# A change to a kernel

A Trainium2 kernel in raw Bass. Each change is traced through the code before it is run; then its result is given, and at the end why.

## The kernel

This version passes the check below. Parts that the changes do not touch are left out, as marked.

~~~python
from contextlib import ExitStack, contextmanager
import concourse.bass as bass
from concourse import mybir
P = 128
N, D = 3125, 64
E = 100000
R = 32
H = 5
HD = H * D
DE = 128
NB = N // 125
NR = P * NB
J = 784
EP = P * J
BIG = 1.0e38
WHOLE = 1.5 * 2.0 ** 23
# ... lines 17 to 22 stand in the diff
ALU = mybir.AluOpType
ACT = mybir.ActivationFunctionType
X = mybir.AxisListType.X
class Chain:
    def __init__(self, eng, sem):
        self.eng, self.sem, self.n, self.turn = eng, sem, 0, None
    def count(self):
        return self.n if self.turn is None else self.turn + self.n
    def mark(self, ins):
        self.n += 1
        ins.then_inc(self.sem, 1)
        return self.count()
    def wait(self, at=None):
        self.eng.wait_ge(self.sem, self.count() if at is None else at)
    def link(self, ins):
        self.mark(ins)
        self.wait()
    def begin(self, i, each):
        self.before, self.each, self.turn = self.n, each, i * each
    def end(self, turns):
        assert self.n - self.before == self.each, (self.n - self.before, self.each)
        self.n = self.before + self.each * turns
        self.turn = None
class Space:
    used = {}
    def __init__(self, nc, ctx):
        self.nc, self.ctx, self.sems = nc, ctx, []
    def sb(self, name, shape, dt=f32):
        return self.ctx.enter_context(self.nc.sbuf_tensor(self.own(name), shape, dt))
    def ps(self, name, shape, dt=f32):
        return self.ctx.enter_context(self.nc.psum_tensor(self.own(name), shape, dt))
    def sem(self, name):
        self.sems.append(self.ctx.enter_context(self.nc.semaphore(self.own(name))))
        return self.sems[-1]
    def pool_sem(self, g, n):
        self.sems.append(g.pool_sems[n])
        return g.pool_sems[n]
    def own(self, name):
        used = Space.used
        used[name] = used.get(name, 0) + 1
        return name if used[name] == 1 else f"{name}_{used[name]}"
@contextmanager
def phase(nc):
# ... lines 66 to 70 left out
            def _(pool):
                pool.dma_reset()
                for sem in s.sems:
                    pool.sem_clear(sem)
def setup(nc, g, a):
    g.srcI, g.dstI = g.sb("srcI", [P, J], i32), g.sb("dstI", [P, J], i32)
    g.hpS, g.hpD = g.sb("hpS", [P, J], i32), g.sb("hpD", [P, J], i32)
    g.cont, g.isend, g.notend = g.sb("cont", [P, J]), g.sb("isend", [P, J]), g.sb("notend", [P, J])
    g.Lm, g.Rm = g.sb("Lm", [P, J]), g.sb("Rm", [P, J])
    g.x = g.sb("x", [P, NB, D])
    g.ident = g.sb("ident", [P, P])
    g.contLrow, g.contRrow = g.sb("contLrow", [P, P]), g.sb("contRrow", [P, P])
    g.dinv, g.has, g.nothas = g.sb("dinv", [P, NB]), g.sb("has", [P, NB]), g.sb("nothas", [P, NB])
    g.idxEnd, g.idxCar = g.sb("idxEnd", [P, NB], i32), g.sb("idxCar", [P, NB], i32)
    g.idxStart, g.row0 = g.sb("idxStart", [P, NB], i32), g.sb("row0", [P, 1], i32)
    with phase(nc) as s:
        etI = s.sb("etI", [P, J], i32)
        edge_rows = s.sb("edge_rows", [P, 2], i32)
        dstF = s.sb("dstF", [P, J])
# ... lines 90 to 92 left out
        iotaI = s.sb("iotaI", [P, P], i32)
# ... lines 94 to 96 left out
        ones = s.sb("ones", [P, P])
        lower = s.sb("lower", [P, P])
        diag = s.sb("diag", [P, 2, P])
# ... lines 100 to 102 left out
        cols = s.sb("cols", [P, 2, 2, K])
# ... lines 104 to 107 left out
        loaded = s.sem("loaded")
        cleared = s.sem("cleared")
        made = s.sem("made")
        dve = s.sem("dve")
        hot = [s.sem(f"hot{k}") for k in range(2)]
        counted = [s.sem(f"counted{k}") for k in range(2)]
        split = s.sem("split")
        rows = s.sem("rows")
# ... lines 116 to 224 left out
            def _(act):
                act.wait_ge(sq, 1)
                act.activation(g.dinv[:, :], w[:, 5, :], ACT.Sqrt).then_inc(sqd, 1)
# ... lines 228 to 251 left out
        stage = s.sb("stage", [P, 2, R, 2 * D])
        zero = s.sb("zerof", [P, 3236])
        psT = s.ps("psT", [D, 2, 512])
        psH = s.ps("psH", [P, 2, 1024])
        loaded, zeroed, zeros = s.sem("w_loaded"), s.sem("zeroed"), s.sem("zeros_stored")
        turned, xT_ready, x_put = s.sem("turned"), s.sem("xT_ready"), s.sem("x_put")
        made = [s.sem(f"half_made{h}") for h in range(2)]
        evac = [s.sem(f"half_out{h}") for h in range(2)]
        stored = [s.sem(f"hpx_stored{k}") for k in range(2)]
# ... lines 261 to 274 left out
            def _(pool):
                pool.memset(zero[:, :], 0.0).then_inc(zeroed, 1)
                for b in range(NB):
                    if b >= 2:
                        pool.wait_ge(stored[b % 2], 16 * (b // 2))
                    pool.tensor_copy(stage[:, b % 2, :, D:2 * D],
                                     g.x[:, b, :].unsqueeze(1).to_broadcast([P, R, D])).then_inc(x_put, 1)
# ... lines 282 to 320 left out
            def _(v):
                for b in range(NB):
                    v.wait_ge(made[1], b + 1)
                    if b >= 2:
                        v.wait_ge(stored[b % 2], 16 * (b // 2))
                    v.tensor_copy(stage[:, b % 2, R // 2:R, 0:D],
                                  psH[:, 1, :].rearrange("p (r e) -> p r e", e=D)).then_inc(evac[1], 1)
def gather_columns(pool, table, width, index, stage, buf, c, i, k, done, staged):
    c.link(pool.tensor_copy(stage[:, k, :], index[:, bass.ds((i * 2 + k) * K, K)]))
    pool.sem_inc(staged, 1)
    for j in range(K):
        pool.indirect_dma_start(buf[:, k, j, 0:width] if width == buf.shape[3] else buf[:, k, j, D:2 * D], None,
                                table, bass.IndirectOffsetOnAxis(stage[:, k, j:j + 1], 0)).then_inc(done[k], 16)
# ... lines 334 to 342 left out
        stored = [s.sem(f"x_src_stored{k}") for k in range(2)]
        used, kept = [s.sem(f"used{k}") for k in range(2)], [s.sem(f"kept{k}") for k in range(2)]
        summed, tanh, pool_c, dve_c, staged = s.sem("summed"), s.sem("tanh"), s.sem("pool_c"), s.sem("dve_c"), s.sem("staged")
# ... lines 346 to 400 left out
    ps = s.ps("ps_carry", [P, 2, P])
    pt = s.ps("ps_carried", [P, 2, D])
    ready, turned, scanned, back, chain = (s.sem(f"carry_{n}") for n in ("ready", "turned", "scanned", "back", "chain"))
# ... lines 404 to 422 left out
        def _(pe):
            pe.transpose(ps[0:heads, 0, :], last, g.ident[:, :])
            pe.transpose(ps[0:heads, 1, :], first, g.ident[:, :]).then_inc(turned, 1)
            pe.wait_ge(scanned, 1)
            pe.transpose(pt[:, 0, 0:heads], left[0:heads, 0:P], g.ident[0:heads, 0:heads])
            pe.transpose(pt[:, 1, 0:heads], right[0:heads, 1:P + 1], g.ident[0:heads, 0:heads]).then_inc(back, 1)
def softmax(nc, g, heads, selfs=None):
    for stage, combine in (("max", ALU.max), ("sum", ALU.add)):
        with phase(nc) as s:
            run = s.sb("run", [P, 2, J])
# ... lines 433 to 436 left out
            chain, shifted, exped = s.sem("chain"), s.sem("shifted"), s.sem("exped")
# ... lines 438 to 484 left out
                    def _(act):
                        act.wait_ge(shifted, 1)
                        if selfs is not None:
                            act.activation(selfs, selfs, ACT.Exp).then_inc(exped, 1)
                        act.activation(g.score[:, 0:heads, :], g.score[:, 0:heads, :], ACT.Exp).then_inc(exped, 1)
def scan_columns(v, c, out, data, prev, cont):
    for f in range(D):
        last = v.tensor_tensor_scan(out[:, :, f], cont, data[:, :, f], prev[:, f:f + 1], ALU.mult, ALU.add)
    c.link(last)
def weighted_sums(nc, g, name):
    with phase(nc) as s:
        rows, run = s.sb("rows", [P, 2, K, D]), s.sb("run", [P, 2, K, D])
        cs, ws = s.sb("cs", [P, 2, K]), s.sb("ws", [P, 2, K])
        got = [s.sem(f"got{k}") for k in range(2)]
        used, free = [s.sem(f"used{k}") for k in range(2)], [s.sem(f"free{k}") for k in range(2)]
        stored = [s.sem(f"stored{k}") for k in range(2)]
        ready, dve_c = s.sem("ready"), s.sem("dve_c")
# ... lines 502 to 531 left out
            def _(act):
                store_runs(act, g, run, ready, stored, free)
# ... lines 534 to 550 left out
        kept, got_e, got_c, chain = s.sem("kept"), s.pool_sem(g, 0), s.pool_sem(g, 1), s.sem("chain")
        with nc.Block() as block:
            @block.sync
            def _(sp):
                sp.dma_start(g.carry, carried[:, 0, :]).then_inc(kept, 16)
                sp.wait_ge(kept, 16)
# ... lines 557 to 566 left out
            def _(v):
                v.wait_ge(got_e, 16 * NB)
                v.wait_ge(got_c, 16 * NB)
                v.tensor_tensor(out[:, :, :], out[:, :, :], part[:, :, :], ALU.add).then_inc(chain, 1)
                v.wait_ge(chain, 1)
def node_linear(nc, g, srcs, weights, out):
    with phase(nc) as s:
        S, nout = len(srcs), out.shape[3]
        kin = srcs[0].shape[2]
        xT = s.sb("xT", [kin, 2, S, P])
        psT = s.ps("psT", [kin, 2, 512])
        psZ = s.ps("psZ", [P, 2, 512])
        turned, ready, made, evac = (s.sem(n) for n in ("turned", "ready", "made", "evac"))
        with nc.Block() as block:
            @block.tensor
            def _(pe):
                for b in range(NB):
                    for n in range(S):
                        last = pe.transpose(psT[:, b % 2, n * P:(n + 1) * P], srcs[n][:, b, :], g.ident[:, :])
                    last.then_inc(turned, 1)
                    pe.wait_ge(ready, b + 1)
                    if b >= 2:
                        pe.wait_ge(evac, b - 1)
                    for n in range(S):
                        last = pe.matmul(psZ[:, b % 2, n * nout:(n + 1) * nout], xT[:, b % 2, n, :], weights[n],
                                         start=True, stop=True)
                    last.then_inc(made, 1)
            @block.scalar
            def _(act):
                for b in range(NB):
                    act.wait_ge(turned, b + 1)
                    if b >= 2:
                        act.wait_ge(made, b - 1)
                    act.activation(xT[:, b % 2], psT[:, b % 2, 0:S * P].rearrange("k (s e) -> k s e", s=S),
                                   ACT.Copy).then_inc(ready, 1)
            @block.vector
            def _(v):
                for b in range(NB):
                    v.wait_ge(made, b + 1)
                    v.tensor_copy(out[:, b], psZ[:, b % 2, 0:S * nout].rearrange("p (s n) -> p s n", s=S)).then_inc(evac, 1)
                v.wait_ge(evac, NB)
def layernorm(v, c, data, tmp, stat, var_ready, std_ready, at=1):
# ... lines 609 to 615 left out
    v.wait_ge(std_ready, at)
    c.link(v.reciprocal(stat[:, 2, :], stat[:, 2, :]))
    c.link(v.tensor_tensor(data, data, over(stat[:, 2, :]), ALU.mult))
def root(act, stat, var_ready, std_ready, at=1):
    act.wait_ge(var_ready, at)
    act.activation(stat[:, 2, :], stat[:, 1, :], ACT.Sqrt).then_inc(std_ready, 1)
def relation_output(nc, g, a, nbh):
    with phase(nc) as s:
# ... lines 624 to 627 left out
        ps = s.ps("psw", [D, 2, D])
        loaded, turned, chain, var_ready, std_ready = (s.sem(n) for n in ("loaded", "wturned", "chain", "var", "std"))
        with nc.Block() as block:
            @block.sync
            def _(sp):
                sp.dma_start(wr[:, 0, :], a["rw1"]).then_inc(loaded, 16)
                sp.dma_start(wr[:, 1, :], a["rw2"]).then_inc(loaded, 16)
            @block.tensor
            def _(pe):
                pe.wait_ge(loaded, 32)
                for n in range(2):
                    last = pe.transpose(ps[:, n, :], wr[:, n, :], g.ident[0:D, 0:D])
                last.then_inc(turned, 1)
            @block.vector
            def _(v):
                c = Chain(v, chain)
                c.mark(v.tensor_tensor(ab[:, 0], g.x[:, :, :], nbh[:, :, :], ALU.add))
                c.mark(v.tensor_tensor(ab[:, 1], g.x[:, :, :], nbh[:, :, :], ALU.mult))
                v.wait_ge(turned, 1)
                c.link(v.tensor_copy(wT[:, :, :], ps[:, :, :]))
        node_linear(nc, g, [ab[:, 0], ab[:, 1]], [wT[:, 0, :], wT[:, 1, :]], z)
        with nc.Block() as block:
            @block.vector
            def _(v):
                c = Chain(v, chain)
                c.n = 3
                c.link(v.scalar_tensor_tensor(z[:, :, :, :].rearrange("p b s d -> p (b s d)"),
                                              z[:, :, :, :].rearrange("p b s d -> p (b s d)"), 0.01,
                                              z[:, :, :, :].rearrange("p b s d -> p (b s d)"), ALU.mult, ALU.max))
                c.link(v.tensor_tensor(g.x[:, :, :], g.x[:, :, :], z[:, :, 0, :], ALU.add))
                c.link(v.tensor_tensor(g.x[:, :, :], g.x[:, :, :], z[:, :, 1, :], ALU.add))
                layernorm(v, c, g.x[:, :, :], ab[:, 0], stat, var_ready, std_ready)
# ... lines 660 to 711 stand in the diff
            @block.vector
            def _(v):
                c = Chain(v, chain)
                c.link(v.tensor_tensor(y[:, :, :], y[:, :, :], g.dinv[:, :].unsqueeze(2).to_broadcast([P, NB, D]), ALU.mult))
def add_norm(nc, g, terms, first=None):
    with phase(nc) as s:
        tmp, stat = s.sb("tmp", [P, NB, D]), s.sb("stat", [P, 3, NB])
        chain, var_ready, std_ready = s.sem("chain"), s.sem("var"), s.sem("std")
        with nc.Block() as block:
            @block.vector
            def _(v):
                c = Chain(v, chain)
                if first is not None:
                    first(v, c)
                for t in terms:
                    c.link(v.tensor_tensor(g.x[:, :, :], g.x[:, :, :], t, ALU.add))
                layernorm(v, c, g.x[:, :, :], tmp[:, :, :], stat, var_ready, std_ready)
            @block.scalar
            def _(act):
                root(act, stat, var_ready, std_ready)
def put_nodes(nc, g, h, loops=None):
    with phase(nc) as s:
        put, sent, got = s.sem("put"), s.pool_sem(g, 0), s.pool_sem(g, 1)
        with nc.Block() as block:
            @block.sync
            def _(sp):
                sp.dma_start(g.table.rearrange("(p b) d -> p b d", b=NB), h[:, :, :]).then_inc(put, 16)
                if loops is not None:
                    sp.dma_start(g.table_self.rearrange("(p b) d -> p b d", b=NB), loops[:, :, :]).then_inc(put, 16)
            @block.gpsimd
            def _(pool):
                for b in range(NB):
                    at = bass.IndirectOffsetOnAxis(g.idxStart[:, b:b + 1], 0)
                    pool.indirect_dma_start(g.start_rows, at, h[:, b, :], None).then_inc(sent, 16)
                    if loops is not None:
                        pool.indirect_dma_start(g.start_self, at, loops[:, b, :], None).then_inc(sent, 16)
                at = bass.IndirectOffsetOnAxis(g.row0[:, 0:1], 0)
                pool.wait_ge(put, 16 if loops is None else 32)
                pool.indirect_dma_start(g.row_start[:, :], None, g.table, at).then_inc(got, 16)
                if loops is not None:
                    pool.indirect_dma_start(g.row_self[:, :], None, g.table_self, at).then_inc(got, 16)
                pool.wait_ge(got, 16 if loops is None else 32)
                pool.wait_ge(sent, 16 * NB if loops is None else 32 * NB)
def split_bias(nc, row, b3, ones3):
    n = b3.shape[1]
    with phase(nc) as s:
        low = s.sb("low", [1, 3, n], bf16)
        moved, chain, split = s.sem("b_moved"), s.sem("b_chain"), s.sem("b_split")
        with nc.Block() as block:
            @block.sync
            def _(sp):
                sp.wait_ge(split, 1)
                for q in range(3):
                    sp.dma_start(b3[q:q + 1, :], low[0:1, q, :]).then_inc(moved, 16)
                sp.wait_ge(moved, 48)
            @block.vector
            def _(v):
# ... lines 769 to 774 left out
                v.sem_inc(split, 1)
def gated_convolution(nc, g, a):
    G = 4
    NG = K // G
    with phase(nc) as s:
# ... lines 780 to 785 left out
            def _(sp):
                sp.dma_start(row[0:1, 0:D], a["bf"].rearrange("(o n) -> o n", o=1)).then_inc(b_in, 16)
                sp.dma_start(row[0:1, D:2 * D], a["bs"].rearrange("(o n) -> o n", o=1)).then_inc(b_in, 16)
                sp.wait_ge(b_in, 32)
        split_bias(nc, row[0:1, :], b3, ones3)
        stage = s.sb("stage_i", [P, 2, K], i32)
        both = s.sb("both", [P, 2, K, 2 * D])
# ... lines 793 to 796 left out
        gate, core = s.sb("gate", [P, 4, G, D]), s.sb("core", [P, 4, G, D])
        msg, run = s.sb("msg", [P, 2, K, D]), s.sb("run", [P, 2, K, D])
        cs = s.sb("cs", [P, 2, K])
        psB, psE, psZ = s.ps("psB", [P, 2, G, P]), s.ps("psE", [P, 2, G, P]), s.ps("psZ", [P, 2, G, P])
        two = lambda name: [s.sem(f"{name}{k}") for k in range(2)]
        loaded_s, loaded_e, used, spread, free, stored = (
            two(n) for n in ("starts_in", "ea_in", "slot_used", "spread", "free", "stored"))
        got = [s.pool_sem(g, k) for k in range(2)]
        ready, dve_c, pool_c, staged, w_in = s.sem("ready"), s.sem("dve_c"), s.sem("pool_c"), s.sem("staged"), s.sem("w_in")
        turned, both_out, ea_out, made, logs, low, sig, chained, multiplied = (
            s.sem(n) for n in ("turned", "both_out", "ea_out", "made", "logs", "low", "sig", "chained", "multiplied"))
# ... lines 808 to 956 left out
        loaded, chain = t.sem("loaded"), t.sem("chain")
# ... lines 958 to 987 left out
        chain = s.sem("chain")
        with nc.Block() as block:
            @block.vector
            def _(v):
                c = Chain(v, chain)
                c.mark(v.tensor_copy(hh[:, :, 0:D], h[:, :, :]))
                c.link(v.tensor_copy(hh[:, :, D:2 * D], h[:, :, :]))
# ... lines 995 to 1006 left out
def gat_scores(nc, g):
    G = 2
    NG = K // G
    with phase(nc) as s:
        stage = s.sb("stage_i", [P, 2, K], i32)
        both, starts = s.sb("both", [P, 2, K, 2 * D]), s.sb("starts", [P, 2, K, D])
        bothT, lz = s.sb("bothT", [P, 2, G, P]), s.sb("lz", [P, 2, G, H, D + 1])
        sc, cs = s.sb("sc", [P, 2, K, H]), s.sb("cs", [P, 2, K])
        psB, psZ = s.ps("psB", [P, 2, 512]), s.ps("psZ", [P, 2, G, 512])
        two = lambda name: [s.sem(f"{name}{k}") for k in range(2)]
        loaded_s, used, spread, stored, kept = (two(n) for n in ("starts_in", "slot_used", "spread", "stored", "kept"))
        got = [s.pool_sem(g, k) for k in range(2)]
        dve_c, pool_c, staged, turned, out, made, leaky, prod, scored = (
            s.sem(n) for n in ("dve_c", "pool_c", "staged", "turned", "both_out", "made", "leaky", "prod", "scored"))
# ... lines 1021 to 1131 left out
        at = s.sb("at_starts", [P, J, H])
        loaded, chain = s.sem("loaded"), s.sem("chain")
        with nc.Block() as block:
            @block.sync
            def _(sp):
                sp.dma_start(at[:, :, :].rearrange("p j h -> p (j h)"),
                             g.start_self[0:EP, :].rearrange("(p j) h -> p (j h)", p=P)).then_inc(loaded, 16)
            @block.vector
            def _(v):
                c = Chain(v, chain)
                v.wait_ge(loaded, 16)
                for h in range(H):
                    c.mark(v.tensor_tensor_scan(selfs[:, h, :], g.cont[:, :], at[:, :, h], g.row_self[:, h:h + 1], ALU.mult, ALU.add))
                c.wait()
def gather_loop_weights(nc, g, selfs, loops):
    with phase(nc) as s:
        at = s.sb("at_edges", [P, J, H])
        turned, kept, got, chain = s.sem("turned"), s.sem("kept"), s.pool_sem(g, 0), s.sem("chain")
# ... lines 1150 to 1159 left out
            def _(sp):
                sp.wait_ge(turned, 1)
                sp.dma_start(g.self_weight[0:EP, :].rearrange("(p j) h -> p (j h)", p=P),
                             at[:, :, :].rearrange("p j h -> p (j h)")).then_inc(kept, 16)
            @block.gpsimd
            def _(pool):
                pool.wait_ge(kept, 16)
                for b in range(NB):
                    pool.indirect_dma_start(loops[:, b, :], None, g.self_weight,
                                            bass.IndirectOffsetOnAxis(g.idxEnd[:, b:b + 1], 0)).then_inc(got, 16)
def gat_sums(nc, g):
    G = 2
    NG = K // G
    with phase(nc) as s:
        rows, msg, run = s.sb("rows", [P, 2, K, D]), s.sb("msg", [P, 2, K, D]), s.sb("run", [P, 2, K, D])
        rowsT, prod = s.sb("rowsT", [D, 2, G, P]), s.sb("prod", [P, 2, G, HD])
        ws, cs = s.sb("ws", [P, 2, K, H]), s.sb("cs", [P, 2, K])
        psT, psZ = s.ps("psT", [D, 2, 512]), s.ps("psZ", [P, 2, G, 512])
        two = lambda name: [s.sem(f"{name}{k}") for k in range(2)]
        got, used, free = (two(n) for n in ("got", "slot_used", "free"))
        stored = [s.pool_sem(g, k) for k in range(2)]
        dve_c, begun, turned, out, made, weighed, summed, ready = (
            s.sem(n) for n in ("dve_c", "begun", "turned", "rows_out", "made", "weighed", "summed", "ready"))
        grp = lambda i, n: i * (2 * NG) + (n + 1)
        with nc.Block() as block:
# ... lines 1185 to 1193 left out
            def _(pool):
                store_runs(pool, g, run, ready, stored, free)
            @block.tensor
            def _(pe):
                for k in range(2):
                    pe.sem_inc(used[k], 1)
                with pe.Fori(0, NCH // 2) as i:
                    for n in range(2 * NG + 1):
# ... lines 1202 to 1212 left out
                        if n >= 1:
# ... lines 1214 to 1217 left out
                            for j in range(G):
                                pe.matmul(psZ[:, q % 2, j, 0:HD], g.ones3[:, :], g.bl3[:, :], start=True, stop=False)
                                last = pe.matmul(psZ[:, q % 2, j, 0:HD], rowsT[:, q % 2, j, :], g.wl[:, :],
# ... lines 1221 to 1224 left out
            def _(act):
                with act.Fori(0, NCH // 2) as i:
# ... lines 1227 to 1232 left out
                    act.wait_ge(made, grp(i, 2 * NG - 1))
            @block.vector
            def _(v):
                c = Chain(v, dve_c)
                c.link(v.memset(run[:, 1, K - 1, :], 0.0))
                with v.Fori(0, NCH // 2) as i:
# ... lines 1239 to 1242 left out
                    for n in range(2 * NG + 1):
                        if n < 2 * NG:
                            k, m = divmod(n, NG)
                            v.wait_ge(made, grp(i, n))
                            if n >= 2:
                                v.wait_ge(summed, grp(i, n - 2))
# ... lines 1249 to 1252 left out
                        if n >= 1:
# ... lines 1254 to 1256 left out
                            v.tensor_reduce(msg[:, k, m * G:(m + 1) * G, :],
                                            prod[:, q % 2].rearrange("p g (h c) -> p g c h", h=H), X, ALU.add).then_inc(summed, 1)
                            if m == NG - 1:
                                v.wait_ge(summed, grp(i, q))
                                v.wait_ge(free[k], i + 1)
                                scan_columns(v, c, run[:, k], msg[:, k], run[:, 1 - k, K - 1, :], cs[:, k, :])
                                v.sem_inc(ready, 1)
                c.end(NCH // 2)
                c.link(v.tensor_copy(g.tail[:, :], run[:, 1, K - 1, :]))
def gat_layer(nc, g, a, layer, h, out):
    with phase(nc) as s:
# ... lines 1268 to 1280 left out
        with phase(nc) as t:
            xl, acc = t.sb("xl", [P, NB, 1, HD]), t.sb("acc", [P, NB, D])
            chain = t.sem("chain")
            node_sums(nc, g, acc)
            node_linear(nc, g, [h[:, :, :]], [g.wl[:, :]], xl)
            with nc.Block() as block:
                @block.vector
                def _(v):
                    c = Chain(v, chain)
                    flat = xl[:, :, 0, :]
                    c.link(v.tensor_tensor(flat, flat, g.bl[:, :].unsqueeze(1).to_broadcast([P, NB, HD]), ALU.add))
                    c.link(v.tensor_tensor(flat.rearrange("p b (h c) -> p b h c", h=H),
                                           flat.rearrange("p b (h c) -> p b h c", h=H),
                                           loops[:, :, :].unsqueeze(3).to_broadcast([P, NB, H, D]), ALU.mult))
                    for n in range(H):
                        c.link(v.tensor_tensor(acc[:, :, :], acc[:, :, :], xl[:, :, 0, n * D:(n + 1) * D], ALU.add))
                    c.link(v.tensor_tensor(acc[:, :, :], acc[:, :, :], g.bias[:, :].unsqueeze(1).to_broadcast([P, NB, D]), ALU.add))
                    c.link(v.tensor_scalar(out[:, :, :], acc[:, :, :], 0.0, None, ALU.max))
def build(nc, a, out, upto=99, start=0):
    Space.used = {}
    g = Space(nc, ExitStack())
    def scratch(name, shape):
        return nc.dram_tensor(name, shape, f32, kind="Internal").ap()
    g.hpx = scratch("hpx", (NR * R, 2 * D))
    g.x_src = scratch("x_src", (EP, D))
# ... lines 1306 to 1311 stand in the diff
    g.self_weight = scratch("self_weight", (EP + P, H))
    with g.ctx:
        g.pool_sems = [g.sem(f"pool_dma{n}") for n in range(4)]
        setup(nc, g, a)
# ... lines 1316 to 1325 stand in the diff
                if upto <= 2:
                    return
                softmax(nc, g, 1)
                if upto <= 3:
                    return
                weighted_sums(nc, g, "L0")
            with phase(nc) as s:
                nbh = s.sb("nbh", [P, NB, D])
                node_sums(nc, g, nbh)
                if upto <= 4:
                    return
# ... lines 1337 to 1344 stand in the diff
                        @block.vector
# ... lines 1346 to 1359 stand in the diff
                agg = s.sb("agg", [P, NB, D])
                node_sums(nc, g, agg)
                def gated(v, c):
                    c.link(v.tensor_tensor(agg[:, :, :], agg[:, :, :], g.x[:, :, :], ALU.add))
                    c.link(v.tensor_scalar(agg[:, :, :], agg[:, :, :], 0.0, None, ALU.max))
                add_norm(nc, g, [agg[:, :, :]], gated)
        if upto <= 8:
            return
        with phase(nc) as s:
            h1 = s.sb("h1", [P, NB, D])
            gat_layer(nc, g, a, 1, g.x, h1)
            if upto <= 9:
# ... lines 1372 to 1374 left out
            loaded = s.sem("fc_loaded")
            with nc.Block() as block:
                @block.sync
                def _(sp):
                    sp.dma_start(fc[:, :], a["Wfc"]).then_inc(loaded, 16)
                    sp.dma_start(bfc[:, :], a["bfc"].partition_broadcast(P)).then_inc(loaded, 16)
                    sp.wait_ge(loaded, 32)
            node_linear(nc, g, [h1[:, :, :]], [fc[:, :]], z)
            add_norm(nc, g, [z[:, :, 0, :], bfc[:, :].unsqueeze(1).to_broadcast([P, NB, D])])
            stored = s.sem("out_stored")
            with nc.Block() as block:
                @block.sync
                def _(sp):
                    sp.dma_start(out.rearrange("(p b) d -> p b d", b=NB), g.x[0:N // NB, :, :]).then_inc(stored, 16)
                    sp.wait_ge(stored, 16)
# ... lines 1390 to 1396 left out
def program(inputs, upto=99, start=0):
# ... lines 1398 to 1416 left out
~~~

## The check

Each version is built for the chip and then run in the instruction-level simulator with its race detector on. The run must end, and the outputs must be finite and agree with the reference within bounds. A version can fail by a data race, a semaphore race, a deadlock, NaN or inf, wrong values, a read of memory that it has not written, or a refusal by the build. The simulator fills memory that was never written with NaN and refuses most reads of bytes that still belong to an earlier tile. The race detector takes semaphore waits and drains, with what follows from them, as order. Queue order serves between TensorE's matmuls and transposes, except in the row-tile case below; on another engine it does not order a compute instruction's write after an earlier compute instruction's read, whatever the distance. It also counts as data races, when nothing orders them, two engines on one PSUM bank and 32-partition quadrant, reads included; two matmuls from different row tiles of one tiling mode into one bank and quadrant; and two Pool instructions in which different Q7 cores both read or both write the same 16 partitions, the cores being counted from each operand's start partition. A wait on an engine's compute instruction covers its earlier compute instructions. Most reads of SBUF or PSUM bytes last written under another tensor's name are refused, padding included.

## Change 1, to the kernel above

~~~diff
--- before.py
+++ after.py
@@ -17,6 +17,17 @@
 LN_EPS = 1.0e-5
 K = 28
 NCH = J // K
+CE = 128
+CH = EP // CE
+WD = 5
+NW = N // WD
+TS = 25
+TC = TS * WD
+NT = 57
+S = NT * TS
+SP = 95
+SQ = S // SP
+assert S >= CH + N // WD + 1 and SP * SQ == S and NB % WD == 0
 f32 = mybir.dt.float32
 bf16 = mybir.dt.bfloat16
 i32 = mybir.dt.int32
@@ -660,52 +671,307 @@
             @block.scalar
             def _(act):
                 root(act, stat, var_ready, std_ready)
-def propagate(nc, g, y, tmp):
-    with phase(nc) as s:
-        stage = s.sb("stage_i", [P, 2, K], i32)
-        rows, run = s.sb("rows", [P, 2, K, D]), s.sb("run", [P, 2, K, D])
-        cs = s.sb("cs", [P, 2, K])
-        got = [s.pool_sem(g, k) for k in range(2)]
-        used, free = [s.sem(f"used{k}") for k in range(2)], [s.sem(f"free{k}") for k in range(2)]
-        stored = [s.sem(f"stored{k}") for k in range(2)]
-        ready, dve_c, pool_c, staged = s.sem("ready"), s.sem("dve_c"), s.sem("pool_c"), s.sem("staged")
-        scaled, put = s.sem("scaled"), s.sem("put")
-        with nc.Block() as block:
-            @block.sync
-            def _(sp):
-                sp.wait_ge(scaled, 1)
-                sp.dma_start(g.table.rearrange("(p b) d -> p b d", b=NB), tmp[:, :, :]).then_inc(put, 16)
-                store_runs(sp, g, run, ready, stored, free)
+def adjacency(nc, g, a):
+    g.same, g.prefix = g.step.sb("same", [SP, SQ]), g.step.sb("prefix", [SP, SQ])
+    g.hand = g.step.sb("hand", [SP, SP])
+    g.last_step = g.step.sb("last_step", [NW // WD, NB // WD], i32)
+    with phase(nc) as s:
+        colsT = s.sb("colsT", [P, 2, S], bf16)
+        iotaB = s.sb("iotaB", [P, P], bf16)
+        with phase(nc) as t:
+            first_i, first = t.sb("first_i", [CH // 7, 7], i32), t.sb("first", [CH // 7, 7])
+            ones, iotaI = t.sb("ones", [P, P]), t.sb("iotaI", [P, P], i32)
+            diag = t.sb("diag", [CH // 7, 7, CH // 7])
+            win, begin = t.sb("win", [P, CH]), t.sb("begin", [P, CH])
+            chunk_i, stepG_i, stepR_i, win_i = (t.sb("chunk_i", [P, 7, CH // 7], i32), t.sb("stepG_i", [SP, SQ], i32),
+                                                t.sb("stepR_i", [SP, SQ + 1], i32), t.sb("win_i", [NW // WD, WD], i32))
+            stepG, stepR, winF = t.sb("stepG", [SP, SQ]), t.sb("stepR", [SP, SQ + 1]), t.sb("winF", [NW // WD, WD])
+            before = t.sb("before", [P, SQ + 1, CH], bf16)
+            chG, chR, chW = t.sb("chG", [SP, SQ]), t.sb("chR", [SP, SQ + 1]), t.sb("chW", [NW // WD, WD])
+            chG_i = t.sb("chG_i", [SP, SQ], i32)
+            raw = t.sb("raw", [SP, 2, SQ, CE], i32)
+            srcF, dstF, quo = t.sb("srcF_c", [SP, SQ, CE]), t.sb("dstF_c", [SP, SQ, CE]), t.sb("quo", [SP, SQ, CE])
+            shift, band, diag2 = t.sb("shift", [SP, SP]), t.sb("band", [SP, SP]), t.sb("diag2", [SP, SP])
+            psW, psS, psT = t.ps("psW", [P, 2, 512]), t.ps("psS", [P, 512]), t.ps("psT", [P, 2, 512])
+            loaded, made, dve, cols, wide, flags, spread, turned, taken = (
+                t.sem(n) for n in ("loaded", "made", "dve", "cols", "wide", "flags", "spread", "turned", "taken"))
+            got, rows_in = t.pool_sem(g, 0), t.sem("rows_in")
+            with nc.Block() as block:
+                @block.sync
+                def _(sp):
+                    sp.dma_start(first_i[:, :].unsqueeze(2), a["dst"].rearrange("(p q e) -> p q e", q=7, e=CE)[:, :, 0:1],
+                                 allow_slow_non_contiguous=True).then_inc(loaded, 16)
+                    sp.wait_ge(loaded, 16)
+                @block.gpsimd
+                def _(pool):
+                    pool.memset(ones[:, :], 1.0).then_inc(made, 1)
+                    pool.iota(iotaI[:, :], pattern=[[1, P]], base=0, channel_multiplier=0).then_inc(made, 1)
+                    pool.iota(chunk_i[:, :, :], pattern=[[1, 7], [7, CH // 7]], base=0, channel_multiplier=0).then_inc(made, 1)
+                    pool.iota(stepG_i[:, :], pattern=[[SP, SQ]], base=0, channel_multiplier=1).then_inc(made, 1)
+                    pool.iota(stepR_i[:, :], pattern=[[1, SQ + 1]], base=-1, channel_multiplier=SQ).then_inc(made, 1)
+                    pool.iota(win_i[:, :], pattern=[[1, WD]], base=0, channel_multiplier=WD).then_inc(made, 1)
+                    pool.wait_ge(made, 6)
+                    pool.memset(band[:, :], 0.0).then_inc(made, 1)
+                    pool.wait_ge(made, 7)
+                    pool.affine_select(out=band[:, :], in_=band[:, :], compare_op=ALU.not_equal, fill=1.0,
+                                       base=1, pattern=[[-1, SP]], channel_multiplier=1).then_inc(made, 1)
+                    pool.wait_ge(made, 8)
+                    pool.wait_ge(cols, 1)
+                    for q in range(SQ):
+                        for n, name in enumerate(("src", "dst")):
+                            pool.indirect_dma_start(raw[:, n, q, :], None, a[name].rearrange("(c e) -> c e", e=CE),
+                                                    bass.IndirectOffsetOnAxis(chG_i[:, q:q + 1], 0)).then_inc(got, 16)
+                    pool.wait_ge(got, 2 * SQ * 16)
+                    pool.sem_inc(rows_in, 1)
+                @block.tensor
+                def _(pe):
+                    pe.wait_ge(wide, 1)
+                    for q in range(7):
+                        at = (q % 4) * (CH // 7)
+                        last = pe.matmul(psW[:, q // 4, at:at + CH // 7], ones[0:CH // 7, :], diag[:, q, :], start=True, stop=True)
+                    last.then_inc(spread, 1)
+                    pe.wait_ge(flags, 1)
+                    pe.matmul(psS[0:SP, 0:SP], ones[0:SP, 0:SP], diag2[:, :], start=True, stop=True).then_inc(spread, 1)
+                    pe.wait_ge(wide, 2)
+                    for q in range(SQ):
+                        if q >= 2:
+                            pe.wait_ge(taken, q - 1)
+                        pe.transpose(psT[:, q % 2, 0:SP], quo[:, q, :], g.ident[0:SP, 0:SP])
+                        pe.transpose(psT[:, q % 2, P:P + SP], dstF[:, q, :], g.ident[0:SP, 0:SP]).then_inc(turned, 1)
+                @block.vector
+                def _(v):
+                    c = Chain(v, dve)
+                    v.wait_ge(loaded, 16)
+                    v.wait_ge(made, 8)
+                    c.mark(v.tensor_copy(iotaB[:, :], iotaI[:, :]))
+                    c.mark(v.tensor_copy(stepG[:, :], stepG_i[:, :]))
+                    c.mark(v.tensor_copy(stepR[:, :], stepR_i[:, :]))
+                    c.mark(v.tensor_copy(winF[:, :], win_i[:, :]))
+                    c.mark(v.tensor_copy(begin[:, :], chunk_i[:, :, :].rearrange("p q c -> p (q c)")))
+                    c.link(v.tensor_copy(first[:, :], first_i[:, :]))
+                    c.link(v.tensor_scalar(first[:, :], first[:, :], 1.0 / WD, -0.4, ALU.mult, ALU.add))
+                    c.link(v.tensor_scalar(first[:, :], first[:, :], WHOLE, -WHOLE, ALU.add, ALU.add))
+                    c.link(v.tensor_tensor(diag[:, :, :], first[:, :].unsqueeze(2).to_broadcast([CH // 7, 7, CH // 7]),
+                                           g.ident[0:CH // 7, 0:CH // 7].unsqueeze(1).to_broadcast([CH // 7, 7, CH // 7]), ALU.mult))
+                    v.sem_inc(wide, 1)
+                    v.wait_ge(spread, 1)
+                    half = 4 * (CH // 7)
+                    c.mark(v.tensor_copy(win[:, 0:half], psW[:, 0, 0:half]))
+                    c.link(v.tensor_copy(win[:, half:CH], psW[:, 1, 0:CH - half]))
+                    c.link(v.tensor_tensor(begin[:, :], begin[:, :], win[:, :], ALU.add))
+                    def chunks(out, bounds, at, rows, n):
+                        c.link(v.tensor_tensor(before[0:rows, 0:n, :], bounds[0:rows, :].unsqueeze(1).to_broadcast([rows, n, CH]),
+                                               at[:, :].unsqueeze(2).to_broadcast([rows, n, CH]), ALU.is_le))
+                        c.link(v.tensor_reduce(out[:, :], before[0:rows, 0:n, :], X, ALU.add))
+                        c.link(v.tensor_scalar(out[:, :], out[:, :], -1.0, None, ALU.add))
+                    chunks(chG, begin, stepG, SP, SQ)
+                    c.link(v.tensor_scalar(chG[:, :], chG[:, :], 0.0, None, ALU.max))
+                    c.link(v.tensor_copy(chG_i[:, :], chG[:, :]))
+                    v.sem_inc(cols, 1)
+                    chunks(chR, begin, stepR, SP, SQ + 1)
+                    c.link(v.tensor_tensor(g.same[:, :], chR[:, 1:SQ + 1], chR[:, 0:SQ], ALU.subtract))
+                    c.link(v.tensor_tensor_scan(g.prefix[:, :], g.same[:, :], g.same[:, :], 1.0, ALU.mult, ALU.min))
+                    c.link(v.tensor_scalar(diag2[:, :], g.ident[0:SP, 0:SP], g.prefix[:, SQ - 1:SQ], None, ALU.mult))
+                    v.sem_inc(flags, 1)
+                    chunks(chW, win, winF, NW // WD, WD)
+                    c.link(v.tensor_scalar(chW[:, :], chW[:, :], 0.0, None, ALU.max))
+                    c.link(v.tensor_tensor(chW[:, :], chW[:, :], winF[:, :], ALU.add))
+                    c.link(v.tensor_copy(g.last_step[:, :], chW[:, :]))
+                    v.wait_ge(spread, 2)
+                    c.mark(v.memset(shift[:, 0:1], 0.0))
+                    c.link(v.tensor_copy(shift[:, 1:SP], psS[0:SP, 0:SP - 1]))
+                    c.link(v.tensor_tensor_scan(g.hand[:, :], shift[:, :], band[:, :], 0.0, ALU.mult, ALU.add))
+                    c.link(v.tensor_tensor(stepG[:, :], stepG[:, :], chG[:, :], ALU.subtract))
+                    c.link(v.tensor_scalar(stepG[:, :], stepG[:, :], float(WD * NB), None, ALU.mult))
+                    v.wait_ge(rows_in, 1)
+                    c.mark(v.tensor_copy(srcF[:, :, :], raw[:, 0]))
+                    c.link(v.tensor_copy(dstF[:, :, :], raw[:, 1]))
+                    c.link(v.tensor_scalar(quo[:, :, :], srcF[:, :, :], 1.0 / NB, -0.48, ALU.mult, ALU.add))
+                    c.link(v.tensor_scalar(quo[:, :, :], quo[:, :, :], WHOLE, -WHOLE, ALU.add, ALU.add))
+                    c.link(v.scalar_tensor_tensor(srcF[:, :, :], quo[:, :, :], -float(NB), srcF[:, :, :], ALU.mult, ALU.add))
+                    c.link(v.scalar_tensor_tensor(dstF[:, :, :], dstF[:, :, :], float(NB), srcF[:, :, :], ALU.mult, ALU.add))
+                    c.link(v.tensor_tensor(dstF[:, :, :], dstF[:, :, :], stepG[:, :].unsqueeze(2).to_broadcast([SP, SQ, CE]),
+                                           ALU.subtract))
+                    c.link(v.tensor_scalar(dstF[:, :, :], dstF[:, :, :], -1.0, 255.0, ALU.max, ALU.min))
+                    v.sem_inc(wide, 1)
+                    for q in range(SQ):
+                        v.wait_ge(turned, q + 1)
+                        v.tensor_copy(colsT[:, 0, q * SP:(q + 1) * SP], psT[:, q % 2, 0:SP])
+                        v.tensor_copy(colsT[:, 1, q * SP:(q + 1) * SP], psT[:, q % 2, P:P + SP]).then_inc(taken, 1)
+                    v.wait_ge(taken, SQ)
+        cols = s.sb("cols", [P, 2, 2, TS], bf16)
+        hot = s.sb("hot", [P, 2, 2 * TS, P], bf16)
+        tile = s.sb("tile", [P, 2, NB, TC], bf16)
+        psA = s.ps("psA", [P, 4, 512])
+        GS = 4
+        NG = (TS + GS - 1) // GS
+        dve_c = s.sem("dve_c")
+        hot_made, hot_used, stored = ([s.sem(f"{n}{k}") for k in range(2)] for n in ("hot_made", "hot_used", "stored"))
+        counted, moved = s.sem("counted"), s.sem("moved")
+        def steps(i, k, c, v):
+            c.link(v.tensor_copy(cols[:, k], colsT[:, :, bass.ds(i * TS, TS)]))
+            v.tensor_tensor(hot[:, k], cols[:, k].rearrange("p n s -> p (n s)").unsqueeze(2).to_broadcast([P, 2 * TS, P]),
+                            iotaB[:, :].unsqueeze(1).to_broadcast([P, 2 * TS, P]), ALU.is_equal).then_inc(hot_made[k], 1)
+        with nc.Block() as block:
+            @block.vector
+            def _(v):
+                c = Chain(v, dve_c)
+                with v.Fori(0, NT // 2) as i:
+                    c.begin(i, 2)
+                    for k in range(2):
+                        v.wait_ge(hot_used[k], i + 1)
+                        steps(i * 2 + k, k, c, v)
+                c.end(NT // 2)
+                v.wait_ge(hot_used[0], NT // 2 + 1)
+                steps(NT - 1, 0, c, v)
+            @block.tensor
+            def _(pe):
+                for k in range(2):
+                    pe.sem_inc(hot_used[k], 1)
+                def products(i, k, turn):
+                    pe.wait_ge(hot_made[k], i + 1)
+                    for n in range(NG):
+                        at = k * NG + n
+                        pe.wait_ge(moved, turn + 2 * NG + at - 3)
+                        for j in range(min(GS, TS - n * GS)):
+                            st = n * GS + j
+                            last = pe.matmul(psA[:, at % 4, j * TC:(j + 1) * TC], hot[:, k, st, :], hot[:, k, TS + st, 0:TC],
+                                             start=True, stop=True)
+                        last.then_inc(counted, 1)
+                    pe.wait_ge(counted, turn + at + 1)
+                    pe.sem_inc(hot_used[k], 1)
+                with pe.Fori(0, NT // 2) as i:
+                    for k in range(2):
+                        products(i, k, i * (2 * NG))
+                pe.wait_ge(moved, 2 * NG * (NT // 2 + 1))
+                products(NT // 2, 0, 2 * NG * (NT // 2))
+            @block.scalar
+            def _(act):
+                act.sem_inc(moved, 2 * NG)
+                for k in range(2):
+                    act.sem_inc(stored[k], 16)
+                def move(i, k, turn):
+                    act.wait_ge(stored[k], i * 16 + 16)
+                    for n in range(NG):
+                        at, m = k * NG + n, min(GS, TS - n * GS)
+                        act.wait_ge(counted, turn + at + 1)
+                        act.activation(tile[:, k, :, n * GS * WD:(n * GS + m) * WD],
+                                       psA[:, at % 4, 0:m * TC].rearrange("p (s a) -> p a s", a=NB), ACT.Copy).then_inc(moved, 1)
+                with act.Fori(0, NT // 2) as i:
+                    for k in range(2):
+                        move(i, k, i * (2 * NG))
+                move(NT // 2, 0, 2 * NG * (NT // 2))
+            @block.sync
+            def _(sp):
+                def store(t, k, at):
+                    sp.wait_ge(moved, at)
+                    sp.dma_start(g.adj[bass.ds(t * P, P), :] if not isinstance(t, int) else g.adj[t * P:(t + 1) * P, :],
+                                 tile[:, k].rearrange("p a c -> p (a c)")).then_inc(stored[k], 16)
+                with sp.Fori(0, NT // 2) as i:
+                    for k in range(2):
+                        store(i * 2 + k, k, i * (2 * NG) + 2 * NG + (k + 1) * NG)
+                store(NT - 1, 0, 2 * NG * (NT // 2) + 3 * NG)
+                sp.wait_ge(stored[0], (NT // 2 + 2) * 16)
+                sp.wait_ge(stored[1], (NT // 2 + 1) * 16)
+def propagate(nc, g, y):
+    with phase(nc) as s:
+        parts = s.sb("parts", [P, NB, 3, D], bf16)
+        with phase(nc) as t:
+            rest = t.sb("rest", [P, NB, D])
+            chain = t.sem("chain")
+            with nc.Block() as block:
+                @block.vector
+                def _(v):
+                    c = Chain(v, chain)
+                    c.link(v.tensor_tensor(rest[:, :, :], y[:, :, :], g.dinv[:, :].unsqueeze(2).to_broadcast([P, NB, D]), ALU.mult))
+                    for n in range(3):
+                        c.link(v.tensor_copy(parts[:, :, n, :], rest[:, :, :]))
+                        if n < 2:
+                            c.link(v.tensor_tensor(rest[:, :, :], rest[:, :, :], parts[:, :, n, :], ALU.subtract))
+        B = 3
+        tile, z = s.sb("tile", [P, B, NB, TC], bf16), s.sb("z", [TC, B, D])
+        psY = s.ps("psY", [P, B, 512])
+        three = lambda name: [s.sem(f"{name}{k}") for k in range(B)]
+        tile_in, used, product, summed, stored = (three(n) for n in ("tile_in", "used", "product", "summed", "stored"))
+        with nc.Block() as block:
+            @block.sync
+            def _(sp):
+                with sp.Fori(0, NT // B) as i:
+                    for k in range(B):
+                        sp.wait_ge(used[k], i + 1)
+                        sp.dma_start(tile[:, k].rearrange("p a c -> p (a c)"),
+                                     g.adj[bass.ds((i * B + k) * P, P), :]).then_inc(tile_in[k], 16)
+            @block.tensor
+            def _(pe):
+                for k in range(B):
+                    pe.sem_inc(used[k], 1)
+                with pe.Fori(0, NT // B) as i:
+                    for k in range(B):
+                        pe.wait_ge(tile_in[k], i * 16 + 16)
+                        pe.wait_ge(summed[k], i + 1)
+                        for b in range(NB):
+                            last = pe.matmul(psY[0:TC, k, 0:3 * D], tile[:, k, b, :], parts[:, b].rearrange("p n c -> p (n c)"),
+                                             start=b == 0, stop=b == NB - 1)
+                        last.then_inc(product[k], 1)
+                        pe.wait_ge(product[k], i + 1)
+                        pe.sem_inc(used[k], 1)
+            @block.vector
+            def _(v):
+                for k in range(B):
+                    v.sem_inc(summed[k], 1)
+                with v.Fori(0, NT // B) as i:
+                    for k in range(B):
+                        v.wait_ge(product[k], i + 1)
+                        v.wait_ge(stored[k], i * 16 + 16)
+                        v.tensor_reduce(z[:, k, :], psY[0:TC, k, 0:3 * D].rearrange("p (n c) -> p c n", n=3), X, ALU.add
+                                        ).then_inc(summed[k], 1)
+            @block.scalar
+            def _(act):
+                for k in range(B):
+                    act.sem_inc(stored[k], 16)
+                with act.Fori(0, NT // B) as i:
+                    for k in range(B):
+                        act.wait_ge(summed[k], i + 2)
+                        act.dma_start(g.step_rows[bass.ds((i * B + k) * TC, TC), :], z[:, k, :]).then_inc(stored[k], 16)
+                for k in range(B):
+                    act.wait_ge(stored[k], (NT // B + 1) * 16)
+    with phase(nc) as s:
+        acc, back = s.sb("acc", [SP, SQ, WD * D]), s.sb("back", [SP, WD * D])
+        psH = s.ps("psH", [P, 512])
+        loaded, chain, tails, handed, ready, put, got = (
+            s.sem("loaded"), s.sem("chain"), s.sem("tails"), s.sem("handed"), s.sem("ready"), s.sem("put"), s.pool_sem(g, 0))
+        with nc.Block() as block:
+            @block.sync
+            def _(sp):
+                rows = lambda ap: ap.rearrange("(p q d) c -> p q (d c)", p=SP, d=WD)
+                sp.dma_start(acc[:, :, :], rows(g.step_rows)).then_inc(loaded, 16)
+                sp.wait_ge(ready, 1)
+                sp.dma_start(rows(g.step_sums), acc[:, :, :]).then_inc(put, 16)
+            @block.vector
+            def _(v):
+                c = Chain(v, chain)
+                v.wait_ge(loaded, 16)
+                for q in range(1, SQ):
+                    c.link(v.scalar_tensor_tensor(acc[:, q, :], acc[:, q - 1, :], g.same[:, q:q + 1], acc[:, q, :], ALU.mult, ALU.add))
+                v.sem_inc(tails, 1)
+                v.wait_ge(handed, 1)
+                c.link(v.tensor_copy(back[:, :], psH[0:SP, 0:WD * D]))
+                for q in range(SQ):
+                    c.mark(v.scalar_tensor_tensor(acc[:, q, :], back[:, :], g.prefix[:, q:q + 1], acc[:, q, :], ALU.mult, ALU.add))
+                c.wait()
+                v.sem_inc(ready, 1)
+            @block.tensor
+            def _(pe):
+                pe.wait_ge(tails, 1)
+                pe.matmul(psH[0:SP, 0:WD * D], g.hand[:, :], acc[:, SQ - 1, :], start=True, stop=True).then_inc(handed, 1)
             @block.gpsimd
             def _(pool):
-                c = Chain(pool, pool_c)
                 pool.wait_ge(put, 16)
-                with pool.Fori(0, NCH // 2) as i:
-                    c.begin(i, 2)
-                    for k in range(2):
-                        pool.wait_ge(used[k], i + 1)
-                        gather_columns(pool, g.table, D, g.srcI, stage, rows, c, i, k, got, staged)
-                c.end(NCH // 2)
-            @block.vector
-            def _(v):
-                c = Chain(v, dve_c)
-                c.link(v.tensor_tensor(tmp[:, :, :], y[:, :, :], g.dinv[:, :].unsqueeze(2).to_broadcast([P, NB, D]), ALU.mult))
-                v.sem_inc(scaled, 1)
-                for k in range(2):
-                    v.sem_inc(used[k], 1)
-                c.link(v.memset(run[:, 1, K - 1, :], 0.0))
-                with v.Fori(0, NCH // 2) as i:
-                    c.begin(i, 4)
-                    for k in range(2):
-                        c.link(v.tensor_copy(cs[:, k, :], g.cont[:, bass.ds((i * 2 + k) * K, K)]))
-                        v.wait_ge(got[k], i * (16 * K) + 16 * K)
-                        v.wait_ge(free[k], i + 1)
-                        scan_columns(v, c, run[:, k], rows[:, k], run[:, 1 - k, K - 1, :], cs[:, k, :])
-                        v.sem_inc(used[k], 1)
-                        v.sem_inc(ready, 1)
-                c.end(NCH // 2)
-                c.link(v.tensor_copy(g.tail[:, :], run[:, 1, K - 1, :]))
-    node_sums(nc, g, y)
+                for q in range(WD):
+                    pool.indirect_dma_start(y[0:NW // WD, q * WD:(q + 1) * WD, :].rearrange("p b c -> p (b c)"), None,
+                                            g.step_sums.rearrange("(s d) c -> s (d c)", d=WD),
+                                            bass.IndirectOffsetOnAxis(g.last_step[:, q:q + 1], 0)).then_inc(got, 16)
+                pool.wait_ge(got, WD * 16)
     with phase(nc) as s:
         chain = s.sem("chain")
         with nc.Block() as block:
@@ -1306,6 +1572,8 @@
     g.scanned = scratch("scanned", (EP + P, D))
     g.carry = scratch("carry", (P, D))
     g.table = scratch("table", (NR, D))
+    g.adj = nc.dram_tensor("adj", (NT * P, NB * TC), bf16, kind="Internal").ap()
+    g.step_rows, g.step_sums = scratch("step_rows", (S * WD, D)), scratch("step_sums", (S * WD, D))
     g.start_rows = scratch("start_rows", (EP + NR, D))
     g.table_self = scratch("table_self", (NR, H))
     g.start_self = scratch("start_self", (EP + NR, H))
@@ -1316,10 +1584,10 @@
         g.tail = g.sb("tail", [P, D])
         if upto <= 0:
             return
-        relation_table(nc, g, a)
-        if upto <= 1:
-            return
         if start <= 0:
+            relation_table(nc, g, a)
+            if upto <= 1:
+                return
             with phase(nc) as s:
                 g.score = s.sb("score", [P, 1, J])
                 relation_scores(nc, g, a)
@@ -1337,8 +1605,9 @@
                 relation_output(nc, g, a, nbh)
             if upto <= 5:
                 return
+        if start <= 1:
             with phase(nc) as s:
-                y, tmp = s.sb("y", [P, NB, D]), s.sb("ytmp", [P, NB, D])
+                y = s.sb("y", [P, NB, D])
                 with phase(nc) as t:
                     copied = t.sem("copied")
                     with nc.Block() as block:
@@ -1346,14 +1615,16 @@
                         def _(v):
                             v.tensor_copy(y[:, :, :], g.x[:, :, :]).then_inc(copied, 1)
                             v.wait_ge(copied, 1)
-                for _ in range(4 if upto != 6 else 1):
-                    propagate(nc, g, y, tmp)
+                g.step = s
+                adjacency(nc, g, a)
+                for _ in range(4):
+                    propagate(nc, g, y)
                 add_norm(nc, g, [y[:, :, :]])
             if upto <= 7:
                 return
         g.row_start = g.sb("row_start", [P, D])
         g.row_self = g.sb("row_self", [P, H])
-        if start <= 1:
+        if start <= 2:
             put_nodes(nc, g, g.x)
             gated_convolution(nc, g, a)
             with phase(nc) as s:
~~~

### Trace

1. Hunks in order.
- Constants: CH=784, WD=5, NW=625, TS=25, TC=125, NT=57, S=1425, SP=95, SQ=15.
- `adjacency` replaces the gather part. Its first block uses `psW` (2 banks), `psS` (1), `psT` (2), `before`, `raw`, and semaphores `made`, `wide`, `cols`, `flags`, `spread`, `turned`, `taken`, `got`, `rows_in`.
- Its second block uses `cols`, `hot`, `tile`, `psA` (4 banks), and semaphores `hot_made`, `hot_used`, `counted`, `moved`, `stored`.
- `propagate` becomes dense matmuls through `psY` (3 banks), `parts`, `tile`, `z`, then `acc`, `back`, `psH`.
- `build` adds DRAM `adj`, `step_rows`, `step_sums`, drops `tmp`, and moves the `start` and `upto` branches.

2. Constants. 95*15=1425 and 784+625+1=1410, so the assert holds. NT*TC=7125=S*WD matches `step_rows`. The length of `a["dst"]` must be 784*128=100352; the lines that give it are left out.

3. Is the floor right? For dst=5w+r, `1/WD` and `-0.4` give w-0.4 to w+0.4, which rounds to w. For src=25p+b the result lies within 0.48 of p. Both hold.

4. Does `win` match its chunk? `psW` column q*112+c holds first[c,q], which is chunk 7c+q. `chunk_i` with pattern [[1,7],[7,112]] gives q+7c. They match. Bank 0 takes 448 columns, bank 1 takes 336.

5. Order in the first block. PE waits `wide` 1, which Vector raises after `made` 8, so `ones` is written. `psS` follows `flags`, and `shift` waits `spread` 2. Pool gathers wait `cols` 1, and `got` is awaited at 2*15*16=480 before `rows_in`. The transpose of q=2 waits `taken` 1, the release of bank 0; q=14 waits 13, the release by q=12. That closes the `psT` question.

6. Carry arithmetic. `hand` has 1 at m=k+1 from `band`, since base 1+p-m is zero there, and is then multiplied by full[m-1]. The prefix scan gives the product of `same`. `last_step` for w is the last chunk with win<=w, plus w, at most 783+624=1407. All consistent.

7. Second block, Vector. Turn 0: `hot_used[0]` >=1 is met by PE's initial increment; `steps` copies `cols[:, k]`, links (chain 1), then writes `hot` and increments `hot_made[0]`. Each turn adds two links, matching `c.begin(i, 2)`. Turn 27 reaches 56, and the tail gives 57 after `hot_used[0]` >=29=1+28. Overwriting `cols[:, 0]` at turn 1 needs `hot_used[0]` >=2, which follows PE's wait on `hot_made[0]`. Closed.

8. Second block, `psA`. NG=(25+3)//4=7, so a turn has 2*NG=14 groups. PE writes bank `at % 4`, with `at = k * NG + n` running 0..13 in each turn. Its guard is `pe.wait_ge(moved, turn + 2 * NG + at - 3)`, and ScalarE starts with `act.sem_inc(moved, 2 * NG)`, so moved=14+groups evacuated. Turn 0, at=0..3: thresholds 11..14, met at once. at=4: threshold 15, group 0 evacuated, bank 0 free. at=13: threshold 24, groups 0..9 evacuated, bank 1 last used by group 9. Within a turn the distance of four is right.

9. Does the distance of four survive the turn boundary? 14 is not a multiple of 4. At the end of turn 0, at=12 uses bank 0 and at=13 uses bank 1. Turn 1, at=0 uses bank 0 again, with turn=14. The threshold is 14+14+0-3=25, so eleven groups, 0 to 10, need be evacuated. Group 12 in bank 0 is not covered. at=1: threshold 26, groups 0..11, while bank 1 holds group 13. at=2: bank 2 was last used by group 10, threshold 27 covers it. So the first two groups of each turn after the first lack their release.

10. Could another wait supply it? PE before group 14 also waits `hot_made[0]` >=2. Vector raised that after `hot_used[0]` >=2, which PE increments after its own `counted`. Neither involves ScalarE's evacuation. PE's `pe.wait_ge(counted, turn + at + 1)` at the end of k=1 shows that group 13's matmuls finished, not that anyone read them. ScalarE's read of group 12 waits only `counted` >=13 and `stored[1]`. Nothing orders that read, `psA[:, at % 4, 0:m * TC]` with at=12, before the matmul of group 14 into the same bank, all four quadrants. The PSUM page of the Trainium skill says that a TensorE write against a ScalarE read on one bank and quadrant is a collision and must be guarded by a semaphore.

11. The same boundary in a middle turn, i=14: turn=196, threshold 207, groups up to 192 evacuated; the earlier user of bank 0 is group 194. Unordered again. At the tail, `pe.wait_ge(moved, 2 * NG * (NT // 2 + 1))` =406=14+392 covers every group, so only the loop boundaries are open.

12. ScalarE and stores. `tile` is filled in columns 0..124 (n=6 gives 120..124). The store for k=0 in turn 0 waits moved 21, seven groups. The refill waits `stored[0]` 32 at i=1. The final waits, 480 and 464, equal 16 plus 29 and 28 stores. No deadlock.

13. `propagate`. Tile column order (step, d) with a outside matches `tile[:, k, b, :]`. Three bf16 parts carry the fp32 value, and counts of at most 128 are exact in bf16. `psY` bank k waits `summed[k]` i+1, `z` waits `stored[k]`, and the store waits `summed[k]` i+2. 57/3=19 turns with no tail. In the phase with `acc`, the first loop over `acc` is linked step by step and `psH` is read after `handed`.

14. Weighing. Everything before the second block of `adjacency` closes. The missing order at group 14 against group 12 exists on every schedule, since no wait chain joins them, and it is the earliest fault in program order. Wrong adjacency counts could follow but would be met later. The forecast is that the race detector reports a data race on `psA` between PE and ScalarE.

Verdict before the run: it fails with a data race (chance of passing: 4 in 100).

### Result

The version failed with a data race.

~~~text
PsumBankConflict: PSUM bank conflict (core 0): PE WRITE(psA) and the earlier Activation READ(psA) both use PSUM bank 0, partitions 0-31, and nothing orders them: the earlier instruction is Activation instruction #195 and engine PE is only synchronized with Activation instructions through #193.
Prior Instruction I-3419 : ACT Activation wait:S[counted]>=R[Activation_tmp_3416] out=[dt.bfloat16@tile_set+3225:[[6250, 128], [125, 25], [1, 20]]] in=[dt.float32@psA_set:[[2048, 128], [1, 25], [25, 20]], 0, 1, 0] func=ActivationFunctionType.Copy  update:S[moved]++1
Current Instruction I-3216 :  PE Matmult wait:S[moved]>=R[PE_tmp_3213] out=[dt.float32@psA_set:[[2048, 128], [1, 125]]] in=[dt.bfloat16@hot_set+3200:[[12800, 128], [1, 125]], dt.bfloat16@hot_set:[[12800, 128], [1, 128]]] start_tensor_calc=True stop_tensor_calc=True tile_size=(128, 128) tile_position=(0, 0) 
~~~

## Trying a fix

Steps 8 to 11 found this fault. Activation #195 is ScalarE's read of group 12: output offset 3225 = 3125 + 100, so k=1, n=5, bank 0. PE's write is group 14, whose threshold 25 covers groups 0 to 10, ending at #193. Group 15 in bank 1 lacks group 13 likewise.

~~~diff
--- before.py
+++ after.py
@@ -833,5 +833,5 @@
                     for n in range(NG):
                         at = k * NG + n
-                        pe.wait_ge(moved, turn + 2 * NG + at - 3)
+                        pe.wait_ge(moved, turn + 2 * NG + max(at - 3, 0))
                         for j in range(min(GS, TS - n * GS)):
                             st = n * GS + j
~~~

The first four groups of a turn now wait turn + 14, so every earlier turn is evacuated; from at=4 the threshold keeps its distance of four. Turn 0 is met by ScalarE's initial 14, and the tail by 406, so no count can deadlock: ScalarE never needs the later PE group. No space is added. The remaining risk is a fault hidden later in `propagate` or in the values, though the counts there close. Chance of passing: 87 in 100.

The patched version passed the check.

The run confirms the repair for the loop boundary in both banks; the patched version was not run on a chip. It cures the fault: each group's bank is evacuated before PE writes it. It also asks for slightly more than needed: `at=0`, 2 and 3 need counts of turn + 13, 11 and 12 but wait for turn + 14, so group 14 gives up its overlap with the evacuation of group 13. No other printed place needs mending.

## Why change 1 failed

The deciding rule is in the Trainium skill's PSUM page and in the check: a TensorE write and a ScalarE read of one bank and quadrant need a semaphore order between them. The change brought these lines in whole, so nothing guarded them before. A chip can be harmed too: an overlap raises `PSUM_COLLISION` and corrupts the read, and a write that comes first replaces unread sums. No run printed here shows how often that happens on a chip.

The trace in hindsight. The forecast was right. Steps 9 and 10 decided it, and both hold. Step 11 holds as well. The failing run settles the doubt about an unseen order for bank 0. The bank 1 pair has no failing run of its own. The length of `a["dst"]` rested on left-out lines, and the fault did not hang on it.

To carry over. When a loop body picks a PSUM bank by a counter that restarts each turn, check whether the groups per turn are a multiple of the bank count. If they are not, compare the release threshold of the next turn's first groups with the last groups of the turn before.
